# A change to a kernel

A Trainium2 kernel in raw Bass for eight cores. Each change is traced through the code before it is run; then its result is given, and at the end why.

## The inputs

The reference program's inputs, by name, type and shape, before any split over the cores:

~~~text
L0_attn_x: float32 [8, 2048, 1024]
L0_attn_W_kv: float32 [1024, 256]
L0_attn_g_kv: float32 [256]
L0_attn_W_kdec: float32 [256, 1024]
L0_attn_W_vdec: float32 [256, 1024]
L0_attn_W_q: float32 [1024, 512]
L0_attn_W_qdec: float32 [512, 1024]
L0_attn_W_krope: float32 [1024, 512]
L0_attn_W_qrope: float32 [512, 512]
L0_attn_W_o: float32 [1024, 1024]
L0_ffn_gate_w: float32 [8, 1024]
L0_ffn_beta: float32 [8]
L0_ffn_gate_proj_w: float32 [8, 1024, 2048]
L0_ffn_up_proj_w: float32 [8, 1024, 2048]
L0_ffn_down_proj_w: float32 [8, 2048, 1024]
L0_ffn_shared_gate_w: float32 [1, 1024, 2048]
L0_ffn_shared_up_w: float32 [1, 1024, 2048]
L0_ffn_shared_down_w: float32 [1, 2048, 1024]
L1_attn_time_mix_k: float32 [1024]
L1_attn_time_mix_v: float32 [1024]
L1_attn_time_mix_r: float32 [1024]
L1_attn_time_decay: float32 [1024]
L1_attn_time_first: float32 [1024]
L1_attn_Wk: float32 [1024, 1024]
L1_attn_Wv: float32 [1024, 1024]
L1_attn_Wr: float32 [1024, 1024]
L1_attn_Wo: float32 [1024, 1024]
L1_attn_ln_w: float32 [1024]
L1_attn_ln_b: float32 [1024]
L1_ffn_W1: float32 [1024, 4096]
L1_ffn_b1: float32 [4096]
L1_ffn_W2: float32 [4096, 1024]
L1_ffn_b2: float32 [1024]
~~~

## The kernel

This version passes the check below. Parts that the changes do not touch are left out, as marked.

~~~python
import numpy as np
import ml_dtypes
import concourse.bass as bass
import concourse.mybir as mybir
from concourse.bass_utils import run_bass_kernel_spmd
F32 = mybir.dt.float32
BF16 = mybir.dt.bfloat16
AF = mybir.ActivationFunctionType
ALU = mybir.AluOpType
AX = mybir.AxisListType.X
BF = ml_dtypes.bfloat16
T = 2048
NCORES = 8
QG = 512
NQG = T // QG
TC = 512
NTC = T // TC
NPOOL = 12
SHIFT = 10.0
NCH = 4
NPASS = 2
CPP = NCH // NPASS
ROWS = 8 * CPP * 128
NST = 2 * T // 128 + 7
NKEEP = 16
NWB = 4
I32 = mybir.dt.int32
U32 = mybir.dt.uint32
SCALE = float(1.0 / np.sqrt(96.0))
MIXK, MIXV, MIXR, DEC, FIRST, LNW, LNB = range(7)
def qs(qg):
    return slice(qg * QG, (qg + 1) * QG)
def ks(kt):
    return slice(kt * 128, (kt + 1) * 128)
def _fm(a):
    R = a.shape[0] // 128
    return np.ascontiguousarray(a.reshape(R, 128, a.shape[1]).transpose(1, 0, 2))
def _vec(a):
    R = a.shape[0] // 128
    return np.ascontiguousarray(a.reshape(R, 128).T)
# ... lines 41 to 109 left out
class Bump:
    def __init__(self, limit=229376, base=16544):
        self.pos = base
        self.peak = base
        self.limit = limit
    def alloc(self, nbytes):
        off = (self.pos + 31) & ~31
        self.pos = off + nbytes
        self.peak = max(self.peak, self.pos)
        assert self.pos <= self.limit, f"SBUF overflow: {self.pos} > {self.limit}"
        return off
    def mark(self):
        return self.pos
    def reset(self, mark):
        self.pos = mark
def sb(nc, lay, name, shape, dtype):
    n = 1
    for s in shape[1:]:
        n *= s
    nbytes = n * (2 if dtype == BF16 else 4)
    off = lay.alloc(nbytes)
    return nc.alloc_sbuf_tensor_at(name, list(shape), dtype, offset=off)
class NS:
    pass
def region(lay, at):
    r = Bump(lay.limit)
    r.pos = at
    return r
# ... lines 138 to 185 left out
    t.te = [sb(nc, lay, f"te{i}", [128, 8], F32) for i in range(4)]
# ... lines 187 to 209 left out
    t.x1 = [sb(nc, re, "x1a", [128, 4, 1024], F32)]
    t.atile = sb(nc, re, "atile", [128, 8, QG], BF16)
# ... lines 212 to 241 left out
    base = t.base = lay.mark()
# ... lines 243 to 326 left out
NEED = [n for n in dict.fromkeys(L0_INPUTS + L1_INPUTS) if n != "xtok"]
class Sems:
    def __init__(self, nc):
        self.nc = nc
        self.held = {}
    def __getitem__(self, name):
        if name not in self.held:
            self.held[name] = self.nc.alloc_semaphore(name=name)
        return self.held[name]
NCONST = 12
def sp_ln0(sp, t, s, aps, x_in, xtok):
    for name, dst in (("gate_wt", t.gate_wt), ("eye", t.eye), ("ones_sq", t.ones_sq),
                      ("tri", t.tri), ("ramps", t.ramps), ("beta", t.beta), ("gkv", t.gkv),
                      ("ones_row", t.ones_row), ("ones_bf", t.ones_bf),
                      ("ones256", t.ones256), ("mask2", t.mask2)):
        sp.dma_start(out=dst[:], in_=aps[name]).then_inc(s["const"], 16)
    for it in range(16):
        if it % 4 == 0:
            q = it // 4
            if q >= 2:
                sp.wait_ge(s["p_raw"], 4 * (q - 1))
            sp.dma_start(out=t.xf[q % 2][:], in_=x_in[:, :, qs(q)]).then_inc(s[f"xf{q % 2}"], 16)
        if it >= 4:
            sp.wait_ge(s["v_xn"], it - 3)
        sp.dma_start(out=t.xt[it % 4][:], in_=xtok[it]).then_inc(s[f"xt{it % 4}"], 16)
def zero_slots(sp, t, s, dram):
    sp.wait_ge(s["v_z"], 1)
    for j in range(0, NST, 3):
        sp.dma_start(out=dram["x_slots"][j * 128:(j + 3) * 128, :].rearrange(
            "(k p) f -> p k f", p=128), in_=t.zero[:]).then_inc(s["zero"], 16)
# ... lines 357 to 364 left out
    for it in range(17):
# ... lines 366 to 382 left out
    for it in range(17):
# ... lines 384 to 395 left out
def pe_ln0(te, t, s):
    te.wait_ge(s["const"], 16 * (NCONST - 1))
    te.wait_ge(s["v_k"], 2)
    for kc in range(8):
        last = te.matmul(t.pb[7][:, 0:8], t.ones_sq[:], t.gate_wt[:, kc, :],
                         start=(kc == 0), stop=(kc == 7))
    last.then_inc(s["p_ws"], 1)
    for it in range(16):
        q = it // 4
        te.wait_ge(s[f"xf{q % 2}"], 16 * (q // 2 + 1))
        for kc in range(8):
            last = te.matmul(t.pb[6][:, it * 8:it * 8 + 8], t.xf[q % 2][:, kc, ks(it % 4)],
                             t.gate_wt[:, kc, :], start=(kc == 0), stop=(kc == 7))
        last.then_inc(s["p_raw"], 1)
        te.wait_ge(s["v_xn"], it + 1)
        if it >= 2:
            te.wait_ge(s["s_xn"], it - 1)
        ps = t.pb[it % 2].bitcast(BF16)
        for kc in range(8):
            last = te.transpose(ps[:, ks(kc)], t.xn_tok[:, it, ks(kc)], t.eye_bf[:])
        last.then_inc(s["p_xt"], 1)
def over_tiles(row):
    return row.unsqueeze(1).broadcast_to([128, 16, 8])
def over_experts(col):
    return col.broadcast_to([128, 16, 8])
class Chain:
    def __init__(self, v, sem):
        self.v, self.sem, self.n = v, sem, 0
    def done(self, ins):
        ins.then_inc(self.sem, 1)
        self.n += 1
        self.v.wait_ge(self.sem, self.n)
N_MASK = 15
# ... lines 429 to 438 left out
    for it in range(16):
        last = v.max(out=t.m8[:, it, :], in_=t.lb[:, it, :])
    ch.done(last)
    for it in range(16):
# ... lines 443 to 454 left out
def act_route(a, t, s):
    a.wait_ge(s["v_rt"], 12)
    a.activation(t.prob[:], t.pl[:], AF.Sigmoid).then_inc(s["s_pr"], 1)
def pe_route(te, t, s):
    te.wait_ge(s["v_rt"], 12)
    m = t.msk[:].rearrange("p i e -> p (i e)")
    te.matmul(t.pb[6][:, 0:128], t.tri[:], m, start=True, stop=True)
    te.matmul(t.pb[7][:, 0:128], t.ones_sq[:], m, start=True, stop=True).then_inc(s["p_rt"], 1)
# ... lines 463 to 501 left out
def pool_scatter(g, t, s, dram):
    g.wait_ge(s["zero"], 16 * (NST // 3))
    g.wait_ge(s["v_xn"], 16)
    g.wait_ge(s["v_sl"], 1)
    for it in range(16):
        for k in range(2):
            g.indirect_dma_start(
                out=dram["x_slots"], out_offset=bass.IndirectOffsetOnAxis(
                    ap=t.slot[:, it, k:k + 1], axis=0),
                in_=t.xn_tok[:, it, :], in_offset=None).then_inc(s["scat"], 16)
N_CONV = 8 * NCH * 3
def convert(g, s, aps, dram, n):
    if n >= NCV:
        g.wait_ge(s[f"cv{n % NCV}"], 16 * (n // NCV))
    done = s[f"cv{n % NCV}"]
    p, m = n // (N_CONV // NPASS), n % (N_CONV // NPASS)
    rows = slice(m // 3 * 128, m // 3 * 128 + 128)
    if m % 3 < 2:
        cols = slice(m % 3 * 4096, m % 3 * 4096 + 4096)
        g.dma_start(out=dram[f"wgu{p}"][rows, cols], in_=aps["wgu"][p, rows, cols]).then_inc(done, 16)
    else:
        g.dma_start(out=dram[f"wdn{p}"][rows, :], in_=aps["wdn"][p, rows, :]).then_inc(done, 16)
def convert_half(g, s, aps, dram, k):
    n = N_WHOLE + k // 2
    if k >= 4:
        g.wait_ge(s[f"ch{k % 4}"], 16 * (k // 4))
    done = s[f"ch{k % 4}"]
    p, m = n // (N_CONV // NPASS), n % (N_CONV // NPASS)
    rows = slice(m // 3 * 128, m // 3 * 128 + 128)
    name, c0 = ("wgu", m % 3 * 4096) if m % 3 < 2 else ("wdn", 0)
    cols = slice(c0 + k % 2 * 2048, c0 + k % 2 * 2048 + 2048)
    g.dma_start(out=dram[f"{name}{p}"][rows, cols], in_=aps[name][p, rows, cols]).then_inc(done, 16)
def wait_converted(g, s, p):
    for i in range(NCV):
        g.wait_ge(s[f"cv{i}"], 16 * min(N_WHOLE, (p + 1) * N_CONV // NPASS) // NCV)
    if p == 1:
        for i in range(4):
            g.wait_ge(s[f"ch{i}"], 16 * (N_CONV - N_WHOLE) * 2 // 4)
NCV = 3
CV_SH, CV_LAT, CV_HEADS = 24, 8, 40
N_WHOLE = CV_SH + CV_LAT + CV_HEADS
def pe_shared(te, t, s):
    te.wait_ge(s["s_xn"], 16)
    for mc in range(16):
        te.wait_ge(s[f"sgu{mc % NWB}"], 32 * (mc // NWB + 1))
        for q in range(NQG):
            i = mc * NQG + q
            if i >= 2:
                te.wait_ge(s["s_sg"], i - 1)
            for kc in range(8):
                last = te.matmul(t.pb[q % 2][:], t.sg_sb[mc % NWB][:, kc, :],
                                 t.xn[:, kc, qs(q)], start=(kc == 0), stop=(kc == 7))
            last.then_inc(s["p_gu"], 1)
            if i >= 2:
                te.wait_ge(s["v_h"], i - 1)
            for kc in range(8):
                last = te.matmul(t.pb[2 + q % 2][:], t.su_sb[mc % NWB][:, kc, :],
                                 t.xn[:, kc, qs(q)], start=(kc == 0), stop=(kc == 7))
            last.then_inc(s["p_gu"], 1)
        if mc == 0:
            pe_route(te, t, s)
    te.wait_ge(s["sdw"], 16)
    te.wait_ge(s["v_h"], 64)
    for n in range(32):
        it, hf = n // 2, n % 2
        if n >= 2:
            te.wait_ge(s["v_ev"], n - 1)
        for mc in range(16):
            last = te.matmul(t.pb[4 + hf][:], t.hprime[:, mc, ks(it)],
                             t.sd_sb[:, mc, hf * 512:(hf + 1) * 512],
                             start=(mc == 0), stop=(mc == 15))
        last.then_inc(s["p_dn"], 1)
def act_shared(a, t, s):
    for i in range(16 * NQG):
        a.wait_ge(s["p_gu"], 2 * i + 1)
        if i >= 2:
            a.wait_ge(s["v_h"], i - 1)
        a.activation(t.sg[i % 2][:], t.pb[i % 2][:], AF.Silu).then_inc(s["s_sg"], 1)
# ... lines 580 to 593 left out
        it, hf = n // 2, n % 2
# ... lines 595 to 601 left out
def sp_shared(sp, t, s, aps, dram):
    sp.wait_ge(s["p_gu"], 128)
    sp.dma_start(out=t.cosT[:], in_=aps["cosT"]).then_inc(s["trig"], 16)
    sp.dma_start(out=t.sinT[:], in_=aps["sinT"]).then_inc(s["trig"], 16)
    for it in range(16):
        sp.wait_ge(s["v_ev"], 2 * it + 2)
        sp.dma_start(out=dram["shared"][it], in_=t.so[it % 2][:]).then_inc(s[f"so{it % 2}"], 16)
def load_shared(g, t, s, aps, mc):
    b = mc % NWB
    if mc >= NWB:
        g.wait_ge(s["p_gu"], 8 * (mc - NWB + 1))
    g.dma_start(out=t.sg_sb[b][:], in_=aps["sgw"][mc]).then_inc(s[f"sgu{b}"], 16)
    g.dma_start(out=t.su_sb[b][:], in_=aps["suw"][mc]).then_inc(s[f"sgu{b}"], 16)
def pool_shared(g, t, s, aps, dram):
    g.wait_ge(s["v_mv"], 10)
# ... lines 617 to 645 left out
def wait_stores(e, s):
    e.wait_ge(s["so0"], 16 * 8)
    e.wait_ge(s["so1"], 16 * 8)
def wait_shared(e, s):
    e.wait_ge(s["p_dn"], 32)
    e.wait_ge(s["v_ev"], 32)
    e.wait_ge(s["scat"], 16 * 32)
NE = 6
LAG = 2
U_DVE = {"q0": 0, "q1": 1, "q2": 2, "q3": 3, "r0": 4, "r1": 5, "kv0": 6, "kv1": 7,
         "r2": 8, "r3": 9, "r4": 10, "r5": 11, "r6": 12, "r7": 13}
U_PE = ["q0", "q1", "q2", "q3", "kv0", "kv1", "ms", "r0", "r1", "r2", "r3", "r4", "r5", "r6", "r7"]
def up_evicted(e, s, n):
    if n >= 60:
        i = n - 60
        e.wait_ge(s["d_v" if i % 2 == 0 else "a_v"], i // 2 + 1)
    elif U_PE[n % 15] == "ms":
        e.wait_ge(s["a_u"], 4 * (n // 15) + 3)
    else:
        e.wait_ge(s["d_u"], 14 * (n // 15) + U_DVE[U_PE[n % 15]] + 1)
# ... lines 666 to 694 left out
        kt, hf = i // 2, i % 2
# ... lines 696 to 701 left out
def v_dst(t, i):
    kt, hf = i // 2, i % 2
    cell = t.V[:, kt, 4 * hf:4 * hf + 4, :].rearrange("p a (k c) -> p a k c", k=3)
    return cell[:, :, 0:3:2, :]
def v_src(t, i):
    return t.pb[(60 + i) % 6].rearrange("p (a k c) -> p a k c", a=4, k=2)
# ... lines 708 to 725 left out
def dve_lat(v, t, s):
    wait_shared(v, s)
    v.wait_ge(s["trig"], 32)
    for q in range(NQG):
        for oc in range(4):
            v.wait_ge(s["p_u"], 15 * q + oc + 1)
            v.tensor_copy(t.q_c[:, oc, qs(q)], t.pb[(15 * q + oc) % 6]).then_inc(s["d_u"], 1)
        for j in range(8):
            n = 15 * q + 7 + j
# ... lines 735 to 744 left out
            dst, trig = (t.rp[i % 2], t.cosT) if j % 2 == 0 else (t.rr[i % 2], t.sinT)
            v.tensor_mul(dst[:], t.pb[n % 6], trig[:, qs(q)]).then_inc(s["d_u"], 1)
    for i in range(0, 32, 2):
        v.wait_ge(s["p_v"], i + 1)
        v.tensor_copy(v_dst(t, i), v_src(t, i)).then_inc(s["d_v"], 1)
def pool_lat(g, t, s, aps, dram):
# ... lines 751 to 753 left out
    for i in range(16):
# ... lines 755 to 759 left out
        g.wait_ge(s["d_u"], 14 * q + U_DVE[f"r{2 * quad + 1}"] + 1)
        g.tensor_add(t.rk[:, quad, qs(q)], t.rp[i % 2][:], t.rr[i % 2][:]).then_inc(s["g_rk"], 1)
        if i % 2 == 0:
            convert(g, s, aps, dram, CV_SH + i // 2)
def piece(g):
    h, r = g // 20, g % 20
    q = 0 if r < 2 else 1 if r < 6 else 2 if r < 12 else 3
    return h, q, r - q * (q + 1)
def tiles_of(q, i):
    if i < 2 * q:
        return [(2 * i, 0, 0), (2 * i + 1, 512, 0)]
    if i == 2 * q:
        return [(4 * q, 0, 0), (4 * q + 1, 512, 128)]
    return [(4 * q + 2, 0, 256), (4 * q + 3, 256, 384)]
def width(q, i):
    return 1024 if i < 2 * q else 896 if i == 2 * q else 384
def piece_end(a):
    q = a % 4
    return 20 * (a // 4) + (q + 1) * (q + 2)
def task_base(hp):
    return 24 * (hp // 2) + 16 * (hp % 2)
def n_tasks(hp):
    return 16 if hp % 2 == 0 else 8
def rope_task(hp, k):
    return (k // 2, k % 2) if hp % 2 == 0 and k < 8 else None
# ... lines 785 to 804 left out
def dve_task(v, t, s, hp, k):
# ... lines 806 to 809 left out
    if rope:
# ... lines 811 to 816 left out
        dst, trig = (t.rp[i % 2], t.cosT) if what == 0 else (t.rr[i % 2], t.sinT)
        v.tensor_mul(dst[:], ps, trig[:, qs(q)]).then_inc(s["d_t"], 1)
    else:
        c = k - (n_tasks(hp) - 8)
# ... lines 821 to 823 left out
        v.tensor_copy(dst[0:64, 0, qs(c % 4)], ps[0:64, :])
        v.tensor_copy(dst[0:64, 1, qs(c % 4)], ps[64:128, :]).then_inc(s["d_t"], 1)
def pool_task(g, t, s, hp, k):
    rope = rope_task(hp, k)
    if rope and rope[1] == 1:
        quad, q = hp // 2, rope[0]
        i = 4 * quad + q
        g.wait_ge(s["d_t"], task_base(hp) + k + 1)
        if quad >= 2:
            g.wait_ge(s["kq1"], 64 * (quad - 1))
        g.tensor_add(t.rq[:, quad % 2, qs(q)], t.rp[i % 2][:], t.rr[i % 2][:]).then_inc(s["g_rq"], 1)
def task_at(g):
    hp, r = g // 40 + 1, g % 40
    if hp < 8 and r % 2 == 1 and r // 2 < n_tasks(hp):
        return hp, r // 2
    return None
# ... lines 840 to 877 left out
def act_heads(a, t, s):
    for g in range(320):
        h, q, i = piece(g)
        w = width(q, i)
        a.wait_ge(s["p_sc"], g + 1)
        if g >= NE:
            a.wait_ge(s["p_av"], g - NE + 1)
        a.activation(t.expT[g % NE][:, 0:w], t.sc[g % 2][:, 0:w], AF.Exp, bias=t.neg10[:],
                     scale=SCALE).then_inc(s["s_ex"], 1)
# ... lines 887 to 907 left out
def pool_heads(g, t, s, aps, dram, top):
    for k in range(16):
        pool_task(g, t, s, 0, k)
    cv = CV_SH + CV_LAT
    for n in range(320):
        h, q, i = piece(n)
        if task_at(n):
            pool_task(g, t, s, *task_at(n))
        if i >= 2 * q:
            step = 512 if i == 2 * q else 256
            diag = t.expT[n % NE][:, 0:2 * step].rearrange("p (k c) -> p k c", k=2)[:, :, 0:128]
            g.wait_ge(s["s_ex"], n + 1)
            g.tensor_mul(diag, diag, t.mask2[:]).then_inc(s["g_mk"], 1)
        if (cv - CV_SH - CV_LAT) * 320 < CV_HEADS * (n + 1) - 1:
            convert(g, s, aps, dram, cv)
            cv += 1
        if n == 290:
            pool_first_weights(g, t, s, dram, top)
# ... lines 926 to 933 left out
        sp.dma_start(out=t.kT[hp % 2][64:96, hl, :], in_=t.rk[r:r + 32, hp // 2, :]).then_inc(sem, 16)
# ... lines 935 to 937 left out
        sp.dma_start(out=t.qT[hp % 2][64:96, hl, :],
                     in_=t.rq[r:r + 32, hp // 2 % 2, :]).then_inc(sem, 16)
def sp_heads(sp, t, s, dram):
    wait_stores(sp, s)
    sp_kq(sp, t, s, 0)
    for h in range(16):
        for q in range(NQG):
            a = 4 * h + q
            rows = slice(64 * (h % 2), 64 * (h % 2) + 64)
            sp.wait_ge(s["d_n"], a + 1)
            sp.dma_start(out=dram["aout"][rows, h // 2, qs(q)],
                         in_=t.ao[a % 4][rows, :]).then_inc(s[f"ao{a % 4}"], 16)
            if h % 2 == 0 and h < 14 and q == (0 if h // 2 % 2 == 0 else 2):
                sp_kq(sp, t, s, h // 2 + 1)
NT = NPASS * NST
N_STEP = NT * CPP
def wait_heads(e, s):
    for i in range(4):
        e.wait_ge(s[f"ao{i}"], 16 * 16)
def pe_turn(te, t, s, j):
    te.wait_ge(s[f"xs{j % 3}"], 16 * (j // 3 + 1))
    if j >= 1:
        te.wait_ge(s["d_xT"], j)
    ps = t.pb[4].bitcast(BF16)
    for kc in range(8):
        last = te.transpose(ps[:, ks(kc)], t.xs[j % 3][:, ks(kc)], t.eye_bf[:])
    last.then_inc(s["p_tx"], 1)
def pe_experts(te, t, s):
    wait_heads(te, s)
    pe_turn(te, t, s, 0)
    for n in range(N_STEP + 1):
# ... lines 969 to 987 left out
        if n < N_STEP:
# ... lines 989 to 991 left out
            last.then_inc(s["p_up2"], 1)
            if c == 0 and j + 1 < NT:
                pe_turn(te, t, s, j + 1)
        if n >= 1:
# ... lines 996 to 998 left out
            te.wait_ge(s[f"dn{c}"], 16 * (j + 1))
            if c == 0 and j >= 1:
                te.wait_ge(s["d_y"], 2 * j)
            for mt in range(4):
                for hf in range(2):
                    last = te.matmul(t.pb[6 + hf], t.hT[m % 2][:, mt, :],
                                     t.dn_sb[c][:, mt, hf * 512:(hf + 1) * 512],
                                     start=(c == 0 and mt == 0), stop=(c == CPP - 1 and mt == 3))
            last.then_inc(s["p_d"], 1)
def act_experts(a, t, s):
# ... lines 1009 to 1022 left out
def dve_turn(v, t, s, j):
    v.wait_ge(s["p_tx"], j + 1)
    if j >= 2:
        v.wait_ge(s["p_up2"], CPP * (j - 1))
    v.tensor_copy(t.xT[j % 2][:].rearrange("p c n -> p (c n)"),
                  t.pb[4].bitcast(BF16)).then_inc(s["d_xT"], 1)
def keeps(j):
    return j % NST < NKEEP
def y_no(j):
    return max(0, min(j, NST) - NKEEP) + max(0, j - NST)
def dve_y(v, t, s, j):
    v.wait_ge(s["p_d"], CPP * (j + 1))
    first = j < NST
    k = y_no(j)
    if not (first and keeps(j)):
        if k >= 2:
            v.wait_ge(s[f"yo{k % 2}"], 16 * (k // 2))
    if not first:
        if keeps(j):
            v.wait_ge(s["d_y"], 2 * (j - NST) + 2)
# ... lines 1043 to 1045 left out
    for hf in range(2):
# ... lines 1047 to 1053 left out
def dve_experts(v, t, s):
    wait_heads(v, s)
    dve_turn(v, t, s, 0)
    for n in range(N_STEP):
# ... lines 1058 to 1062 left out
        v.tensor_mul(t.h[n % 2][:], t.sge[n % 2][:], t.pb[2 + n % 2]).then_inc(s["d_h"], 1)
        if c == 0 and j + 1 < NT:
            dve_turn(v, t, s, j + 1)
        if c == 0 and j >= 1:
            dve_y(v, t, s, j - 1)
    dve_y(v, t, s, NT - 1)
def gather_gu(g, t, s, dram, j, c, top):
    if j >= 1:
        g.wait_ge(s["p_up2"], CPP * (j - 1) + c + 1)
    g.indirect_dma_start(
        out=t.gu_sb[c][:].rearrange("p a k m -> p (a k m)"), out_offset=None,
        in_=dram[f"wgu{j // NST}"],
        in_offset=bass.IndirectOffsetOnAxis(ap=t.widx[:, j % NST, c:c + 1], axis=0),
        bounds_check=top, oob_is_err=False).then_inc(s[f"gu{c}"], 16)
def gather_dn(g, t, s, dram, j, c, top):
    if j >= 1:
        g.wait_ge(s["p_d"], CPP * (j - 1) + c + 1)
    g.indirect_dma_start(
        out=t.dn_sb[c][:].rearrange("p m n -> p (m n)"), out_offset=None,
        in_=dram[f"wdn{j // NST}"],
        in_offset=bass.IndirectOffsetOnAxis(ap=t.widx[:, j % NST, c:c + 1], axis=0),
        bounds_check=top, oob_is_err=False).then_inc(s[f"dn{c}"], 16)
def pool_first_weights(g, t, s, dram, top):
    g.wait_ge(s["p_sc"], 280)
    g.wait_ge(s["p_t"], 96)
    g.wait_ge(s["d_t"], 96)
    g.wait_ge(s["g_rq"], 16)
    g.wait_ge(s["kq0"], 64 * 4)
    g.wait_ge(s["kq1"], 64 * 4)
    wait_converted(g, s, 0)
    for c in range(CPP):
        gather_gu(g, t, s, dram, 0, c, top)
    for c in range(CPP):
        gather_dn(g, t, s, dram, 0, c, top)
WLIST = (("wo", 8), ("w1", 32), ("wk", 8), ("wv", 8), ("wr", 8), ("wo1", 8), ("w2", 32))
N_WL = 104
WAT = {"wo": 0, "w1": 8, "wk": 40, "wv": 48, "wr": 56, "wo1": 64, "w2": 72}
def wsrc(aps, i):
    for name, n in WLIST:
        if i < n:
            return aps[name][i]
        i -= n
def pool_experts(g, t, s, aps, dram, top):
    wait_heads(g, s)
    n = 0
    i = 0
    for j in range(1, NT):
        if j == NST:
            wait_converted(g, s, 1)
        gather_gu(g, t, s, dram, j, 0, top)
        if j >= 2:
            gather_dn(g, t, s, dram, j - 1, 1, top)
        gather_gu(g, t, s, dram, j, 1, top)
        if n < 2 * (N_CONV - N_WHOLE):
            convert_half(g, s, aps, dram, n)
            n += 1
        elif j >= NST:
            for k in range(3):
                if i < N_WL:
                    if i >= 6:
                        g.wait_ge(s[f"wc{i % 6}"], 16 * (i // 6))
                    g.dma_start(out=dram["wl1"][i], in_=wsrc(aps, i)).then_inc(s[f"wc{i % 6}"], 16)
                    i += 1
        gather_dn(g, t, s, dram, j, 0, top)
        if n < 2 * (N_CONV - N_WHOLE):
            convert_half(g, s, aps, dram, n)
            n += 1
    gather_dn(g, t, s, dram, NT - 1, 1, top)
def sp_experts(sp, t, s, aps, xtok, dram):
    wait_heads(sp, s)
    sp.wait_ge(s["scat"], 16 * 32)
    for j in range(NT + 2):
        if j < NT:
            if j >= 3:
                sp.wait_ge(s["p_tx"], j - 2)
            sp.dma_start(out=t.xs[j % 3][:], in_=dram["x_slots"][ks(j % NST), :]).then_inc(s[f"xs{j % 3}"], 16)
            if j >= NST and not keeps(j):
                m = j - NST - NKEEP
                if m >= 2:
                    sp.wait_ge(s["d_y"], 2 * (j - 2) + 2)
                if m < 2:
                    sp.wait_ge(s["yo0"], 16 * ((y_no(NST) + 1) // 2))
                    sp.wait_ge(s["yo1"], 16 * (y_no(NST) // 2))
                sp.dma_start(out=t.yp[m % 2][:], in_=dram["y_part"][m]).then_inc(s[f"yp{m % 2}"], 16)
        i = j - 2
        if i >= 0 and not (i < NST and keeps(i)):
            k = y_no(i)
            dst = dram["y_part"][i - NKEEP] if i < NST else dram["y_slots"][ks(i - NST), :]
            sp.wait_ge(s["d_y"], 2 * (i + 1))
            sp.dma_start(out=dst, in_=t.y[k % 2][:]).then_inc(s[f"yo{k % 2}"], 16)
        if j == NT - 20:
            sp.dma_start(out=t.l1vecs[:], in_=aps["l1vecs"]).then_inc(s["l1c"], 16)
            sp.dma_start(out=t.b1[:], in_=aps["b1"]).then_inc(s["l1c"], 16)
            sp.dma_start(out=t.atile[:], in_=dram["aout"][:, :, qs(0)]).then_inc(s["l1c"], 16)
        if NT - 19 <= j < NT - 19 + N_EARLY:
            sp_weight(sp, t, s, dram, j - (NT - 19))
        if NT - 5 <= j < NT - 1:
            it = j - (NT - 5)
            sp.dma_start(out=t.x1[0][:, it, :], in_=xtok[it]).then_inc(s["l1c"], 16)
N_EARLY = 11
EARLY_LOADS = 16 * 7
H_FREE = 20
BANK_T = (0, 1, 4, 5, 2, 3, 6, 7)
def wait_experts(e, s):
    e.wait_ge(s["yo0"], 16 * ((y_no(NT) + 1) // 2))
    e.wait_ge(s["yo1"], 16 * (y_no(NT) // 2))
    e.wait_ge(s["p_d"], N_STEP)
def split(ci):
    return (16, 24) if ci == 0 else (8, 20)
def weight_stream():
    out = [("wo", 0, k) for k in range(16)]
    for ci in range(NTC):
        a, b = split(ci)
        out += [("w1", ci, k) for k in range(a)]
        out += [(kind, ci, k) for k in range(8) for kind in ("wk", "wv", "wr")]
        if ci + 1 < NTC:
            out += [("wo", ci + 1, k) for k in range(8)]
        out += [("w1", ci, k) for k in range(a, b)]
        if ci + 1 < NTC:
            out += [("wo", ci + 1, k) for k in range(8, 16)]
        out += [("w1", ci, k) for k in range(b, 32)]
        out += [("wo1", ci, k) for k in range(8)]
        out += [("w2", ci, k) for k in range(32)]
    return out
STREAM = weight_stream()
PLACE = {w: n for n, w in enumerate(STREAM)}
DONE = {"w1": ("p_w1", 32), "wk": ("p_k", 8), "wv": ("p_v1", 8), "wr": ("p_r", 8), "w2": ("p_w2", 32)}
def weight_used(e, s, n):
    kind, ci, k = STREAM[n]
    if kind == "wo":
        e.wait_ge(s["p_uo"], 8 * ci + 4 * (k // 8) + 4)
    elif kind == "wo1":
        e.wait_ge(s["p_y"], 8 * ci + 8)
    else:
        sem, per = DONE[kind]
        e.wait_ge(s[sem], per * ci + k + 1)
def sp_weight(sp, t, s, dram, n):
    kind, ci, k = STREAM[n]
    if n >= NPOOL:
        weight_used(sp, s, n - NPOOL)
    i = WAT[kind] + (k % 8 if kind == "wo" else k)
    sp.wait_ge(s[f"wc{i % 6}"], 16 * (i // 6 + 1))
    sp.dma_start(out=t.pool[n % NPOOL][:], in_=dram["wl1"][i]).then_inc(s[f"pw{n % NPOOL}"], 16)
def weight(te, t, s, kind, ci, k):
    n = PLACE[kind, ci, k]
    te.wait_ge(s[f"pw{n % NPOOL}"], 16 * (n // NPOOL + 1))
    return t.pool[n % NPOOL]
def half(hf):
    return slice(hf * 512, (hf + 1) * 512)
def pe_update(te, t, s, ci, pair):
    if pair == 0:
        te.wait_ge(*((s["l1c"], EARLY_LOADS) if ci == 0 else (s["at"], 16 * ci)))
    w = [weight(te, t, s, "wo", ci, 8 * pair + ic)[:].rearrange("p a b -> p (a b)") for ic in range(8)]
    for it in (2 * pair, 2 * pair + 1):
        if it >= 2:
            te.wait_ge(s["v_um"], 8 * ci + 2 * (it - 1))
        elif ci == 0:
            te.wait_ge(s["d_y"], 2 * NT)
            te.wait_ge(s["a_hT"], N_STEP)
        elif it == 0:
            te.wait_ge(s["a_h"], 32 * (ci - 1) + split(ci - 1)[0])
        else:
            te.wait_ge(s["v_sv"], 8 * ci)
        for hf in range(2):
            ps = t.pb[4 * (it % 2) + hf]
            for ic in range(8):
                last = te.matmul(ps, t.atile[:, ic, ks(it)], w[ic][:, half(hf)],
                                 start=(ic == 0), stop=(ic == 7))
            last.then_inc(s["p_uo"], 1)
def pe_turned(te, t, s, ci):
    for it in range(4):
# ... lines 1234 to 1243 left out
    for kc in range(8):
        if kc in (4, 5) and ci > 0:
            te.wait_ge(s["a_h"], 32 * ci)
        if kc >= 6:
            te.wait_ge(s["a_xe"], 4 * ci + kc - 3)
        for it in range(4):
            last = te.transpose(t.pb[BANK_T[kc]][:, ks(it)], t.xt_tok[:, it, ks(kc)], t.eye[:])
        last.then_inc(s["p_tf"], 1)
def pe_w1(te, t, s, ci, lo, hi):
    a = split(ci)[0]
    for oc in range(lo, hi):
        w = weight(te, t, s, "w1", ci, oc)
        if oc == 0:
            te.wait_ge(s["a_xe"], 4 * ci + 4)
# ... lines 1258 to 1261 left out
        elif oc == a:
            te.wait_ge(s["v_sk"], 8 * ci + 8)
        elif oc not in (1, a + 1):
            te.wait_ge(s["a_h"], 32 * ci + oc - 1)
        ps = t.pb[(0 if oc < a else 2) + oc % 2]
# ... lines 1267 to 1269 left out
def pe_kvr(te, t, s, ci):
    te.wait_ge(s["v_mx"], 8 * ci + 8)
    for oc in range(8):
        for kind, src, b, sem, free, old in (
                ("wk", t.mixk, 2, "p_k", "v_sk", 4), ("wv", t.mixv, 4, "p_v1", "v_sv", 6),
                ("wr", t.mixr, 6, "p_r", "a_sg", 8)):
            w = weight(te, t, s, kind, ci, oc)
            if oc >= 2:
                te.wait_ge(s[free], 8 * ci + oc - 1)
            elif oc == 0 and ci > 0:
                te.wait_ge(s["v_gb"], 8 * (ci - 1) + old)
            for kc in range(8):
# ... lines 1282 to 1284 left out
def pe_out(te, t, s, ci):
    w = [weight(te, t, s, "wo1", ci, kc)[:].rearrange("p a b -> p (a b)") for kc in range(8)]
    te.wait_ge(s["v_rk"], 8 * ci + 8)
    for n in range(8):
        it, hf = n // 2, n % 2
        if n >= 2:
            te.wait_ge(s["a_y"], 8 * ci + n - 1)
        elif ci + 1 < NTC:
            te.wait_ge(s["a_xk"], 8 * (ci + 1) + 3 + n)
        for kc in range(8):
            last = te.matmul(t.pb[4 + hf], t.rkv[:, kc, ks(it)], w[kc][:, half(hf)],
                             start=(kc == 0), stop=(kc == 7))
        last.then_inc(s["p_y"], 1)
    for hf in range(2):
        if hf == 0:
            te.wait_ge(s["a_h"], 32 * ci + 32)
            if ci + 1 < NTC:
                te.wait_ge(s["a_xk"], 8 * (ci + 1) + 6)
        else:
            te.wait_ge(s["a_y"], 8 * ci + 8)
            if ci + 1 < NTC:
                te.wait_ge(s["a_xk"], 8 * (ci + 1) + 8)
        for k in range(16):
            w2 = weight(te, t, s, "w2", ci, 16 * hf + k)[:].rearrange("p a b -> p (a b)")
            for i in range(2):
                ic = 2 * k + i
                for it in range(4):
                    last = te.matmul(t.pb[4 * hf + it], t.h1[:, ic, ks(it)], w2[:, half(i)],
                                     start=(ic == 0), stop=(ic == 31))
            last.then_inc(s["p_w2"], 1)
def pe_l1(te, t, s):
    pe_update(te, t, s, 0, 0)
    pe_update(te, t, s, 0, 1)
    pe_turned(te, t, s, 0)
    for ci in range(NTC):
        a, b = split(ci)
        more = ci + 1 < NTC
        pe_w1(te, t, s, ci, 0, a)
        pe_kvr(te, t, s, ci)
# ... lines 1324 to 1332 left out
def act_gate(a, t, s, ci, it):
    a.wait_ge(s["v_cb"], 2 * (4 * ci + it) + 2)
    a.activation(t.yb[it % 2][:], t.yb[it % 2][:], AF.Silu).then_inc(s["a_su"], 1)
def act_var(a, t, s, ci):
    p = ci % 2
    a.wait_ge(s["v_mv"], 16 + 4 * ci + 4)
    a.activation(t.ln1[p][:], t.mv1[p][:, :, 1], AF.Ln, bias=t.eps5[:],
                 scale=1.0).then_inc(s["a_ln"], 1)
    a.wait_ge(s["a_ln"], 4 * ci + 1)
    a.activation(t.rs1[p][:], t.ln1[p][:], AF.Exp, scale=-0.5).then_inc(s["a_ln"], 1)
def act_var2(a, t, s, ci):
    p = ci % 2
    a.wait_ge(s["v_ls"], 4 * ci + 3)
    a.activation(t.ln2[p][:], t.v2[p][:], AF.Ln, bias=t.eps5[:], scale=1.0).then_inc(s["a_ln"], 1)
    a.wait_ge(s["a_ln"], 4 * ci + 3)
    a.activation(t.rs2[p][:], t.ln2[p][:], AF.Exp, scale=-0.5).then_inc(s["a_ln"], 1)
def act_norm(a, t, s, ci, it):
    p = ci % 2
    a.wait_ge(s["v_ls"], 4 * ci + 2)
    if it == 0 and ci >= 2:
        a.wait_ge(s["v_o"], 8 * (ci - 1))
    a.activation(t.xn_bf[:, it, :], t.x1[p][:, it, :], AF.Identity, bias=t.nmr[p][:, it:it + 1],
                 scale=t.rs1[p][:, it:it + 1]).then_inc(s["a_xb"], 1)
def act_turned(a, t, s, ci):
    for it in range(4):
        a.wait_ge(s["p_tb"], 4 * ci + it + 1)
        a.copy(t.xnb[:, :, ks(it)],
               t.pb[6 + it % 2].bitcast(BF16).rearrange("p (c n) -> p c n", c=8)).then_inc(s["a_xe"], 1)
def act_xt(a, t, s, ci, kc):
    w, b = t.l1vecs[:, LNW, kc:kc + 1], t.l1vecs[:, LNB, kc:kc + 1]
    x, ps = t.xtk[kc % 4], t.pb[BANK_T[kc]]
    if ci > 0:
        a.wait_ge(s["a_xk"], 8 * (ci - 1) + kc + 1)
    if kc >= 4 or ci > 0:
        a.wait_ge(s["v_mx"], 8 * ci + kc - 3)
    a.copy(x[:, 0:1], t.carry_x[ci % 2][:, kc:kc + 1])
    a.wait_ge(s["p_tf"], 8 * ci + kc + 1)
    a.activation(x[:, 1:TC + 1], ps, AF.Identity, bias=b, scale=w)
    a.activation(t.carry_x[1 - ci % 2][:, kc:kc + 1], ps[:, TC - 1:TC], AF.Identity, bias=b,
                 scale=w).then_inc(s["a_xk"], 1)
def act_relu(a, t, s, ci, oc):
    b = (0 if oc < split(ci)[0] else 2) + oc % 2
    a.wait_ge(s["p_w1"], 32 * ci + oc + 1)
    a.activation(t.h1[:, oc, :], t.pb[b], AF.Relu, bias=t.b1[:, oc:oc + 1],
                 scale=1.0).then_inc(s["a_h"], 1)
def act_l1(a, t, s):
# ... lines 1379 to 1382 left out
    for it in range(4):
# ... lines 1384 to 1386 left out
    for it in range(4):
# ... lines 1388 to 1391 left out
    for ci in range(NTC):
# ... lines 1393 to 1419 left out
        if more:
            act_turned(a, t, s, ci + 1)
            for kc in range(4):
                act_xt(a, t, s, ci + 1, kc)
        a.wait_ge(s["v_o"], 8 * ci)
        for n in range(8):
            it, hf = n // 2, n % 2
# ... lines 1427 to 1435 left out
def dve_combine(v, t, s, ci, it):
    b, m = it % 2, 4 * ci + it
    n = 16 * (m // 2 + 1)
    v.wait_ge(s[f"ya{b}"], n)
    v.wait_ge(s[f"sh{b}"], n)
    v.scalar_tensor_tensor(t.sh[b][:], t.ya[b][:], t.prob[:, m, 0:1], t.sh[b][:],
                           ALU.mult, ALU.add).then_inc(s["v_cb"], 1)
    v.wait_ge(s["v_cb"], 2 * m + 1)
    v.wait_ge(s[f"yb{b}"], n)
    v.scalar_tensor_tensor(t.yb[b][:], t.yb[b][:], t.prob[:, m, 1:2], t.sh[b][:],
                           ALU.mult, ALU.add).then_inc(s["v_cb"], 1)
def dve_update(v, t, s, ci, it):
    b, p, m = it % 2, ci % 2, 4 * ci + it
    x = t.x1[p]
    v.wait_ge(s["a_su"], m + 1)
    for hf in range(2):
        v.wait_ge(s["p_uo"], 2 * m + hf + 1)
        v.tensor_mul(t.yb[b][:, half(hf)], t.yb[b][:, half(hf)],
                     t.pb[4 * (it % 2) + hf]).then_inc(s["v_um"], 1)
    v.wait_ge(s["v_um"], 2 * m + 2)
    if ci > 0:
        v.wait_ge(s["xu"], 64 * ci)
    v.tensor_add(x[:, it, :], x[:, it, :], t.yb[b][:]).then_inc(s["v_x1"], 1)
    v.wait_ge(s["v_x1"], m + 1)
    for hf in range(2):
        last = v.bn_stats(out=t.st1[b][:, hf, :], in_=x[:, it, half(hf)])
    last.then_inc(s["v_st"], 1)
    v.wait_ge(s["v_st"], 16 + m + 1)
    v.bn_aggr(out=t.mv1[p][:, it, :], in_=t.st1[b][:]).then_inc(s["v_mv"], 1)
def dve_norm(v, t, s, ci):
# ... lines 1466 to 1476 left out
    for it in range(4):
        v.tensor_scalar(t.xt_tok[:, it, :], t.x1[p][:, it, :], t.mv1[p][:, it, 0:1],
                        t.rr1[p][:, it:it + 1], ALU.subtract, ALU.mult).then_inc(s["v_xt"], 1)
def dve_mixes(v, t, s, ci):
# ... lines 1481 to 1495 left out
def dve_receive(v, t, s, ci, oc):
    v.wait_ge(s["a_sg"], 8 * ci + oc + 1)
    v.wait_ge(s["v_sv"], 8 * ci + oc + 1)
    v.tensor_mul(t.rkv[:, oc, :], t.sk[oc % 2][:], t.R[oc % 2][:]).then_inc(s["v_rk"], 1)
# ... lines 1500 to 1521 left out
def dve_gated(v, t, s, ci, n):
    v.wait_ge(s["a_g"], 8 * ci + n + 1)
    v.tensor_mul(t.g[n % 4][:], t.g[n % 4][:], t.s1[:, n % 4, half(n // 4)]).then_inc(s["v_gm"], 1)
def dve_result(v, t, s, ci, n):
    x = t.x1[ci % 2][:, n % 4, half(n // 4)]
    v.wait_ge(s["v_gm"], 8 * ci + n + 1)
    v.tensor_add(x, x, t.g[n % 4][:]).then_inc(s["v_o"], 1)
def dve_out(v, t, s, ci):
    p = ci % 2
    for it in range(4):
        v.wait_ge(s["a_y"], 8 * ci + 2 * it + 2)
        v.scalar_tensor_tensor(t.s1[:, it, :], t.x1[p][:, it, :], t.rs1[p][:, it:it + 1],
                               t.s1[:, it, :], ALU.mult, ALU.add).then_inc(s["v_s"], 1)
    v.wait_ge(s["v_s"], 4 * ci + 4)
    for hf in range(2):
        v.wait_ge(s["p_w2"], 32 * ci + 16 * (hf + 1))
        if ci > 0 or hf > 0:
            v.wait_ge(s["v_o"], 8 * ci + 4 * hf)
        for it in range(4):
            v.tensor_add(t.g[it][:], t.pb[4 * hf + it], t.b2[:, half(hf)]).then_inc(s["v_gb"], 1)
        for it in range(5):
            if it < 4:
# ... lines 1544 to 1546 left out
def dve_l1(v, t, s):
# ... lines 1548 to 1562 left out
    v.wait_ge(s["b2"], 16)
    for ci in range(NTC):
        if ci + 1 < NTC:
            dve_combine(v, t, s, ci + 1, 0)
            dve_combine(v, t, s, ci + 1, 1)
        dve_kvr(v, t, s, ci)
        if ci + 1 < NTC:
            dve_update(v, t, s, ci + 1, 0)
            dve_update(v, t, s, ci + 1, 1)
# ... lines 1572 to 1575 left out
            dve_norm(v, t, s, ci + 1)
            dve_mixes(v, t, s, ci + 1)
        dve_out(v, t, s, ci)
def load_sh(e, t, s, dram, m):
    if m >= 2:
        e.wait_ge(s["v_cb"], 2 * (m - 2) + 2)
    e.dma_start(out=t.sh[m % 2][:], in_=dram["shared"][m]).then_inc(s[f"sh{m % 2}"], 16)
def gather_y(g, t, s, dram, m, k):
    b = m % 2
    if m >= 2:
        g.wait_ge(*((s["v_cb"], 2 * (m - 2) + 1) if k == 0 else (s["v_x1"], m - 1)))
    dst, name = ((t.ya[b], f"ya{b}"), (t.yb[b], f"yb{b}"))[k]
    g.indirect_dma_start(
        out=dst[:], out_offset=None, in_=dram["y_slots"],
        in_offset=bass.IndirectOffsetOnAxis(ap=t.slot[:, m, k:k + 1], axis=0)).then_inc(s[name], 16)
def sp_l1(sp, t, s, aps, dram):
    wait_experts(sp, s)
    sp.dma_start(out=t.b2[:], in_=aps["b2"]).then_inc(s["b2"], 16)
    for n in range(N_EARLY, len(STREAM)):
        sp_weight(sp, t, s, dram, n)
def pool_l1(g, t, s, xtok, out, dram):
    wait_experts(g, s)
    for m in range(4):
        for k in range(2):
            gather_y(g, t, s, dram, m, k)
        load_sh(g, t, s, dram, m)
    for ci in range(NTC):
        if ci + 1 < NTC:
            g.wait_ge(s["p_uo"], 8 * (ci + 1))
            g.dma_start(out=t.atile[:], in_=dram["aout"][:, :, qs(ci + 1)]).then_inc(s["at"], 16)
            if ci >= 1:
                g.wait_ge(s["out"], 128 * ci)
            for it in range(4):
                m = 4 * (ci + 1) + it
                g.dma_start(out=t.x1[(ci + 1) % 2][:, it, :], in_=xtok[m]).then_inc(s["xu"], 16)
            for it in range(4):
                m = 4 * (ci + 1) + it
                for k in range(2):
                    gather_y(g, t, s, dram, m, k)
                load_sh(g, t, s, dram, m)
        for n in range(8):
            it, hf = n % 4, n // 4
            g.wait_ge(s["v_o"], 8 * ci + n + 1)
            g.dma_start(out=out[4 * ci + it][:, half(hf)],
                        in_=t.x1[ci % 2][:, it, half(hf)]).then_inc(s["out"], 16)
def tensor_program(te, t, s):
    pe_ln0(te, t, s)
    pe_shared(te, t, s)
    pe_lat(te, t, s)
    pe_heads(te, t, s)
    pe_experts(te, t, s)
    pe_l1(te, t, s)
def scalar_program(a, t, s):
    act_ln0(a, t, s)
    act_route(a, t, s)
    act_shared(a, t, s)
    act_lat(a, t, s)
    act_heads(a, t, s)
    act_experts(a, t, s)
    act_l1(a, t, s)
def vector_program(v, t, s):
    ch = Chain(v, s["v_rt"])
    dve_ln0(v, t, s)
    dve_route_a(v, t, s, ch)
    dve_shared(v, t, s, ch)
    dve_lat(v, t, s)
    dve_heads(v, t, s)
    dve_experts(v, t, s)
    dve_l1(v, t, s)
def gpsimd_program(g, t, s, aps, xtok, out, dram):
    pool_shared(g, t, s, aps, dram)
    pool_lat(g, t, s, aps, dram)
    top = g.to_reg(ROWS - 1)
    pool_heads(g, t, s, aps, dram, top)
    pool_experts(g, t, s, aps, dram, top)
    pool_l1(g, t, s, xtok, out, dram)
def sync_program(sp, t, s, aps, x_in, xtok, dram):
    sp_ln0(sp, t, s, aps, x_in, xtok)
    zero_slots(sp, t, s, dram)
    sp_shared(sp, t, s, aps, dram)
    sp_heads(sp, t, s, dram)
    sp_experts(sp, t, s, aps, xtok, dram)
    sp_l1(sp, t, s, aps, dram)
    sp.wait_ge(s["out"], 128 * NTC)
def build_program(packed, const):
    nc = bass.Bass("TRN2", target_bir_lowering=False)
    x_in = nc.dram_tensor("x", [128, 8, T], F32, kind="ExternalInput").ap()
    xtok = nc.dram_tensor("xtok", [16, 128, 1024], F32, kind="ExternalInput").ap()
    out = nc.dram_tensor("out", [16, 128, 1024], F32, kind="ExternalOutput").ap()
    aps = {}
    for nm in NEED:
        a = packed[nm] if nm in packed else const[nm]
        aps[nm] = nc.dram_tensor(nm, list(a.shape), BF16 if a.dtype == BF else F32,
                                 kind="ExternalInput").ap()
    dram = {
        "x_slots": nc.dram_tensor("x_slots", [NST * 128, 1024], BF16, kind="Internal").ap(),
        "y_slots": nc.dram_tensor("y_slots", [NST * 128, 1024], F32, kind="Internal").ap(),
        "shared": nc.dram_tensor("shared", [16, 128, 1024], F32, kind="Internal").ap(),
        "y_part": nc.dram_tensor("y_part", [NST - NKEEP, 128, 1024], F32, kind="Internal").ap(),
        "wgu0": nc.dram_tensor("wgu_bf0", [ROWS, 8192], BF16, kind="Internal").ap(),
        "wgu1": nc.dram_tensor("wgu_bf1", [ROWS, 8192], BF16, kind="Internal").ap(),
        "wdn0": nc.dram_tensor("wdn_bf0", [ROWS, 4096], BF16, kind="Internal").ap(),
        "wdn1": nc.dram_tensor("wdn_bf1", [ROWS, 4096], BF16, kind="Internal").ap(),
        "aout": nc.dram_tensor("aout", [128, 8, T], BF16, kind="Internal").ap(),
        "wl1": nc.dram_tensor("wl1", [N_WL, 128, 8, 128], BF16, kind="Internal").ap(),
    }
    lay = Bump()
    t = NS()
    alloc_all(nc, lay, t)
    ps = nc.alloc_psum_tensor("ps", [128, 8 * QG], F32)
    t.pb = [ps[:, i * QG:(i + 1) * QG] for i in range(8)]
    t.sc = [ps[:, 0:1024], ps[:, 1024:2048]]
    t.acc = [t.pb[4], t.pb[5]]
    s = Sems(nc)
    with nc.Block() as block:
        @block.sync
        def _(e):
            sync_program(e, t, s, aps, x_in, xtok, dram)
        @block.tensor
        def _(e):
            tensor_program(e, t, s)
        @block.vector
        def _(e):
            vector_program(e, t, s)
        @block.scalar
        def _(e):
            scalar_program(e, t, s)
        @block.gpsimd
        def _(e):
            gpsimd_program(e, t, s, aps, xtok, out, dram)
    return nc
def kernel(**inputs):
# ... lines 1708 to 1714 left out
    for b in range(NCORES):
        m = {"x": xs[b], "xtok": np.ascontiguousarray(x[b]).reshape(16, 128, 1024)}
        for nm in NEED:
            m[nm] = packed[nm] if nm in packed else const[nm]
# ... lines 1719 to 1725 left out
~~~

## The check

Each version is built for the chip and then run in the instruction-level simulator with its race detector on. The run must end, and the outputs must be finite and agree with the reference within bounds. A version can fail by a data race, a semaphore race, a deadlock, NaN or inf, wrong values, a read of memory that it has not written, or a refusal by the build. The simulator fills memory that was never written with NaN and refuses most reads of bytes that still belong to an earlier tile.

## Change 1, to the kernel above

~~~diff
--- before.py
+++ after.py
@@ -1094,14 +1094,6 @@
         gather_gu(g, t, s, dram, 0, c, top)
     for c in range(CPP):
         gather_dn(g, t, s, dram, 0, c, top)
-WLIST = (("wo", 8), ("w1", 32), ("wk", 8), ("wv", 8), ("wr", 8), ("wo1", 8), ("w2", 32))
-N_WL = 104
-WAT = {"wo": 0, "w1": 8, "wk": 40, "wv": 48, "wr": 56, "wo1": 64, "w2": 72}
-def wsrc(aps, i):
-    for name, n in WLIST:
-        if i < n:
-            return aps[name][i]
-        i -= n
 def pool_experts(g, t, s, aps, dram, top):
     wait_heads(g, s)
     n = 0
@@ -1117,12 +1109,13 @@
             convert_half(g, s, aps, dram, n)
             n += 1
         elif j >= NST:
-            for k in range(3):
-                if i < N_WL:
-                    if i >= 6:
-                        g.wait_ge(s[f"wc{i % 6}"], 16 * (i // 6))
-                    g.dma_start(out=dram["wl1"][i], in_=wsrc(aps, i)).then_inc(s[f"wc{i % 6}"], 16)
-                    i += 1
+            for kind, k in TABLED[i:i + (2 if j == NST else 1)]:
+                if i >= 2:
+                    g.wait_ge(s[f"wc{i % 2}"], 16 * (i // 2))
+                g.dma_start(out=dram["wl1"][WAT[kind] + k], in_=aps[kind][k]).then_inc(s[f"wc{i % 2}"], 16)
+                i += 1
+            if NT - 19 <= j < NT - 19 + N_EARLY:
+                cast_weight(g, t, s, aps, j - (NT - 19))
         gather_dn(g, t, s, dram, j, 0, top)
         if n < 2 * (N_CONV - N_WHOLE):
             convert_half(g, s, aps, dram, n)
@@ -1154,8 +1147,6 @@
             sp.dma_start(out=t.l1vecs[:], in_=aps["l1vecs"]).then_inc(s["l1c"], 16)
             sp.dma_start(out=t.b1[:], in_=aps["b1"]).then_inc(s["l1c"], 16)
             sp.dma_start(out=t.atile[:], in_=dram["aout"][:, :, qs(0)]).then_inc(s["l1c"], 16)
-        if NT - 19 <= j < NT - 19 + N_EARLY:
-            sp_weight(sp, t, s, dram, j - (NT - 19))
         if NT - 5 <= j < NT - 1:
             it = j - (NT - 5)
             sp.dma_start(out=t.x1[0][:, it, :], in_=xtok[it]).then_inc(s["l1c"], 16)
@@ -1170,7 +1161,7 @@
 def split(ci):
     return (16, 24) if ci == 0 else (8, 20)
 def weight_stream():
-    out = [("wo", 0, k) for k in range(16)]
+    out = [("wo", 0, k) for k in range(8)]
     for ci in range(NTC):
         a, b = split(ci)
         out += [("w1", ci, k) for k in range(a)]
@@ -1187,32 +1178,74 @@
 STREAM = weight_stream()
 PLACE = {w: n for n, w in enumerate(STREAM)}
 DONE = {"w1": ("p_w1", 32), "wk": ("p_k", 8), "wv": ("p_v1", 8), "wr": ("p_r", 8), "w2": ("p_w2", 32)}
+N_WL = 104
+WAT = {"wo": 0, "w1": 8, "wk": 40, "wv": 48, "wr": 56, "wo1": 64, "w2": 72}
+TABLED = [("wo1", k) for k in range(8)] + [("w2", k) for k in range(32)]
+def row(n):
+    kind, ci, k = STREAM[n]
+    return WAT[kind] + (k % 8 if kind == "wo" else k)
+CAST = {}
+for _n, (_kind, _ci, _k) in enumerate(STREAM):
+    if _kind not in ("wo1", "w2") and row(_n) not in CAST:
+        CAST[row(_n)] = _n
+CAST_NO = {n: c for c, n in enumerate(CAST.values())}
+CAST_SEM = [(f"ch{i}", 192) for i in range(4)] + [(f"sgu{i}", 128) for i in range(4)]
 def weight_used(e, s, n):
     kind, ci, k = STREAM[n]
     if kind == "wo":
-        e.wait_ge(s["p_uo"], 8 * ci + 4 * (k // 8) + 4)
+        e.wait_ge(s["p_uo"], 8 if ci == 0 else 8 * ci + 4 * (k // 8) + 4)
     elif kind == "wo1":
         e.wait_ge(s["p_y"], 8 * ci + 8)
     else:
         sem, per = DONE[kind]
         e.wait_ge(s[sem], per * ci + k + 1)
+def cast_done(e, s, c):
+    name, base = CAST_SEM[c % 8]
+    e.wait_ge(s[name], base + 16 * (c // 8 + 1))
+def row_stored(e, s, c):
+    e.wait_ge(s[f"ws{c % 4}"], 16 * (c // 4 + 1))
+def place_free(e, s, n):
+    if n >= NPOOL:
+        weight_used(e, s, n - NPOOL)
+        if n - NPOOL in CAST_NO:
+            row_stored(e, s, CAST_NO[n - NPOOL])
+def cast_weight(g, t, s, aps, n):
+    kind, ci, k = STREAM[n]
+    c = CAST_NO[n]
+    place_free(g, s, n)
+    if c >= 8:
+        cast_done(g, s, c - 8)
+    g.dma_start(out=t.pool[n % NPOOL][:], in_=aps[kind][k]).then_inc(s[CAST_SEM[c % 8][0]], 16)
 def sp_weight(sp, t, s, dram, n):
+    if n in CAST_NO:
+        c = CAST_NO[n]
+        cast_done(sp, s, c)
+        if c >= 4:
+            row_stored(sp, s, c - 4)
+        sp.dma_start(out=dram["wl1"][row(n)], in_=t.pool[n % NPOOL][:]).then_inc(s[f"ws{c % 4}"], 16)
+        return
+    place_free(sp, s, n)
     kind, ci, k = STREAM[n]
-    if n >= NPOOL:
-        weight_used(sp, s, n - NPOOL)
-    i = WAT[kind] + (k % 8 if kind == "wo" else k)
-    sp.wait_ge(s[f"wc{i % 6}"], 16 * (i // 6 + 1))
-    sp.dma_start(out=t.pool[n % NPOOL][:], in_=dram["wl1"][i]).then_inc(s[f"pw{n % NPOOL}"], 16)
+    if (kind, k) in TABLED:
+        i = TABLED.index((kind, k))
+        sp.wait_ge(s[f"wc{i % 2}"], 16 * (i // 2 + 1))
+    else:
+        row_stored(sp, s, CAST_NO[CAST[row(n)]])
+    sp.dma_start(out=t.pool[n % NPOOL][:], in_=dram["wl1"][row(n)]).then_inc(s[f"pw{n % NPOOL}"], 16)
 def weight(te, t, s, kind, ci, k):
     n = PLACE[kind, ci, k]
-    te.wait_ge(s[f"pw{n % NPOOL}"], 16 * (n // NPOOL + 1))
+    if n in CAST_NO:
+        cast_done(te, s, CAST_NO[n])
+    else:
+        before = [m for m in range(n % NPOOL, n + 1, NPOOL) if m not in CAST_NO]
+        te.wait_ge(s[f"pw{n % NPOOL}"], 16 * len(before))
     return t.pool[n % NPOOL]
 def half(hf):
     return slice(hf * 512, (hf + 1) * 512)
 def pe_update(te, t, s, ci, pair):
     if pair == 0:
         te.wait_ge(*((s["l1c"], EARLY_LOADS) if ci == 0 else (s["at"], 16 * ci)))
-    w = [weight(te, t, s, "wo", ci, 8 * pair + ic)[:].rearrange("p a b -> p (a b)") for ic in range(8)]
+    w = [weight(te, t, s, "wo", ci, (8 * pair if ci else 0) + ic)[:].rearrange("p a b -> p (a b)") for ic in range(8)]
     for it in (2 * pair, 2 * pair + 1):
         if it >= 2:
             te.wait_ge(s["v_um"], 8 * ci + 2 * (it - 1))
@@ -1591,33 +1624,45 @@
 def sp_l1(sp, t, s, aps, dram):
     wait_experts(sp, s)
     sp.dma_start(out=t.b2[:], in_=aps["b2"]).then_inc(s["b2"], 16)
-    for n in range(N_EARLY, len(STREAM)):
+    for n in range(len(STREAM)):
         sp_weight(sp, t, s, dram, n)
-def pool_l1(g, t, s, xtok, out, dram):
-    wait_experts(g, s)
-    for m in range(4):
+def load_tokens(g, t, s, xtok, dram, ci):
+    g.wait_ge(s["p_uo"], 8 * ci)
+    g.dma_start(out=t.atile[:], in_=dram["aout"][:, :, qs(ci)]).then_inc(s["at"], 16)
+    if ci >= 2:
+        g.wait_ge(s["out"], 128 * (ci - 1))
+    for it in range(4):
+        g.dma_start(out=t.x1[ci % 2][:, it, :], in_=xtok[4 * ci + it]).then_inc(s["xu"], 16)
+def load_outputs(g, t, s, dram, ci, pair):
+    for m in (4 * ci + 2 * pair, 4 * ci + 2 * pair + 1):
         for k in range(2):
             gather_y(g, t, s, dram, m, k)
         load_sh(g, t, s, dram, m)
+def store_out(g, t, s, out, ci):
+    for n in range(8):
+        it, hf = n % 4, n // 4
+        g.wait_ge(s["v_o"], 8 * ci + n + 1)
+        g.dma_start(out=out[4 * ci + it][:, half(hf)],
+                    in_=t.x1[ci % 2][:, it, half(hf)]).then_inc(s["out"], 16)
+def pool_l1(g, t, s, aps, xtok, out, dram):
+    wait_experts(g, s)
+    load_outputs(g, t, s, dram, 0, 0)
+    load_outputs(g, t, s, dram, 0, 1)
+    for n in sorted(CAST_NO):
+        if n >= N_EARLY:
+            cast_weight(g, t, s, aps, n)
+        if STREAM[n] == ("w1", 0, 12):
+            load_outputs(g, t, s, dram, 1, 0)
+        if STREAM[n] == ("wk", 0, 2):
+            load_tokens(g, t, s, xtok, dram, 1)
+    load_outputs(g, t, s, dram, 1, 1)
     for ci in range(NTC):
-        if ci + 1 < NTC:
-            g.wait_ge(s["p_uo"], 8 * (ci + 1))
-            g.dma_start(out=t.atile[:], in_=dram["aout"][:, :, qs(ci + 1)]).then_inc(s["at"], 16)
-            if ci >= 1:
-                g.wait_ge(s["out"], 128 * ci)
-            for it in range(4):
-                m = 4 * (ci + 1) + it
-                g.dma_start(out=t.x1[(ci + 1) % 2][:, it, :], in_=xtok[m]).then_inc(s["xu"], 16)
-            for it in range(4):
-                m = 4 * (ci + 1) + it
-                for k in range(2):
-                    gather_y(g, t, s, dram, m, k)
-                load_sh(g, t, s, dram, m)
-        for n in range(8):
-            it, hf = n % 4, n // 4
-            g.wait_ge(s["v_o"], 8 * ci + n + 1)
-            g.dma_start(out=out[4 * ci + it][:, half(hf)],
-                        in_=t.x1[ci % 2][:, it, half(hf)]).then_inc(s["out"], 16)
+        if ci + 2 < NTC:
+            load_outputs(g, t, s, dram, ci + 2, 0)
+        store_out(g, t, s, out, ci)
+        if ci + 2 < NTC:
+            load_tokens(g, t, s, xtok, dram, ci + 2)
+            load_outputs(g, t, s, dram, ci + 2, 1)
 def tensor_program(te, t, s):
     pe_ln0(te, t, s)
     pe_shared(te, t, s)
@@ -1648,7 +1693,7 @@
     top = g.to_reg(ROWS - 1)
     pool_heads(g, t, s, aps, dram, top)
     pool_experts(g, t, s, aps, dram, top)
-    pool_l1(g, t, s, xtok, out, dram)
+    pool_l1(g, t, s, aps, xtok, out, dram)
 def sync_program(sp, t, s, aps, x_in, xtok, dram):
     sp_ln0(sp, t, s, aps, x_in, xtok)
     zero_slots(sp, t, s, dram)
@@ -1676,8 +1721,8 @@
         "wgu1": nc.dram_tensor("wgu_bf1", [ROWS, 8192], BF16, kind="Internal").ap(),
         "wdn0": nc.dram_tensor("wdn_bf0", [ROWS, 4096], BF16, kind="Internal").ap(),
         "wdn1": nc.dram_tensor("wdn_bf1", [ROWS, 4096], BF16, kind="Internal").ap(),
+        "wl1": nc.dram_tensor("wl1", [N_WL, 128, 8, 128], BF16, kind="Internal").ap(),
         "aout": nc.dram_tensor("aout", [128, 8, T], BF16, kind="Internal").ap(),
-        "wl1": nc.dram_tensor("wl1", [N_WL, 128, 8, 128], BF16, kind="Internal").ap(),
     }
     lay = Bump()
     t = NS()
~~~

### Trace

1. Hunks in order.
- `WLIST`, `wsrc` go; `N_WL`, `WAT` move down.
- `pool_experts`: the 104-row table fill on six `wc` becomes 40 `TABLED` rows on two `wc`, plus `cast_weight` for n=0..10 into `t.pool`.
- `sp_experts`: its early `sp_weight` calls go.
- `weight_stream`: chunk 0 has 8 `wo`, not 16.
- New: `row`, `CAST`, `CAST_NO`, `CAST_SEM` (reusing `ch0-3` at 192 and `sgu0-3` at 128), `cast_done`, `row_stored` (`ws0-3`), `place_free`; `sp_weight` and `weight` rewritten; `pe_update` reuses 8 `wo` for both pairs.
- `sp_l1` starts at n=0; `pool_l1` reordered with `load_tokens`, `load_outputs`, `store_out`.
- `pool_l1` takes `aps`; `wl1` is declared earlier.

2. Constants. NST = 32+7 = 39, NT = 78. `TABLED` has 40 rows; j runs 39..77, which is 39 trips, two rows on the first: 2+38 = 40. `convert_half` reaches n=48 at j=24, so the `elif` arm is open from j=39. Wait before row i: `wc{i%2} >= 16*(i//2)`, so one DMA per semaphore is in flight. SP reads row i after `16*(i//2+1)`: row 39 needs wc1 at 320, and wc1 gets 20 increments. All rows are written before SP reads them.

3. Stream for chunk 0: n 0-7 wo, 8-23 w1 0..15, 24-47 wk/wv/wr, 48-55 wo of chunk 1 (k 0..7), 56-63 w1 16..23, 64-71 wo (k 8..15), 72-79 w1 24..31, 80-87 wo1, 88-119 w2. `CAST` holds 8+32+24 = 64 rows: n 0..47 are c 0..47, 56..63 are c 48..55, 72..79 are c 56..63. `aps["wo"][k]` has k at most 7, within its 8 rows.

4. Can the reused semaphores be met by old increments? `convert_half` makes 48 halves, 12 per `ch`: 192, the base. `wait_converted(g, s, 1)` at j=39 makes Pool wait for 192 on each before j=59. `sgu{b}`: 4 loads of 2x16 = 128, the base. PE waits for 128 in `pe_shared` and Pool later waits on `p_sc` 280, which PE increments after that, so old increments and waits precede the first cast. Cast c waits for c-8, so each value has one source. Closed. Semaphore names: four `wc` fewer, four `ws` more.

5. Is the cast legal? `g.dma_start` from fp32 `aps` into bf16 `t.pool`: the Trainium skill ties a casting DMA to the GpSimd queue, which is the one used. SP's store to `wl1` is bf16 to bf16, so HWDGE is fine. Shapes are those of the former `wl1` row on both sides.

6. Do the early casts land on live bytes? The allocation of `t.pool` is left out. The former writer, SP at j=59, had waited `d_y` at 2*57+2 = 116. Pool at j=59 has passed `gather_dn(58, 1)`, which waits `p_d` 2*57+2 = 116; PE's matmuls for j=57 waited `d_y` 114, covering `dve_y` through 56. If the kept partials of pass 1 were under the pool, their last read is `dve_y(54)`, `d_y` 110. That is ordered, through PE. Pool has also done `wait_heads`. Slot 11 is still written only after `wait_experts`.

7. Slot reuse. Cast n=12: `weight_used(0)` waits `p_uo` 8, which is both pairs of chunk 0, the ones that now share the 8 `wo` tiles; plus `row_stored(0)`. n=20: `p_w1` 1 and c=8 stored. n=60: n-12=48 is `("wo",1,0)`, `p_uo` 12, not a cast, so no store to wait for. n=79: 67 is `("wo",1,11)`, `p_uo` 16. SP's n=68 follows the cast n=56: `p_w1` 17 and ws0 at 16*13. No writer reaches a slot with a reader outstanding.

8. PE's read. For a cast, `cast_done`; otherwise `pw` at 16 times the number of non-cast loads in that slot up to n. Slot 0: n=48 is the first non-cast (0, 12, 24, 36 are casts), so 16; n=60 and 72 are casts; n=84 is 32. SP issues exactly those, and each load is consumed before the next in its slot. Matches.

9. `wl1` rows in DRAM: written by SP after `cast_done`, re-read by SP after `row_stored(CAST_NO[CAST[row(n)]])`. SP waits `row_stored(c - 4)` before store c, so each `ws` level names one store. Row 0 for n=48 waits c=0. Closed.

10. Does Pool block itself? `load_outputs(0, 1)` for m=3 needs `v_x1` 2, hence `p_uo` 4; PE's wo tiles were cast in the expert phase. `load_outputs(1, 0)` after n=20 needs `v_x1` 3 and 4, which follow `p_uo` 8. DVE blocks in `dve_combine(.., 1, 0)` before `dve_kvr(0)`; its loads are issued at n=20, before any cast that needs kvr progress (n=36 waits on 24). `load_tokens(1)` after n=30 needs only `p_uo` 8.

11. Suspicion: n=76..79 wait `p_uo` 16, which is `pe_update(1, 1)`, yet `load_outputs(1, 1)` comes after the loop. PE for it=2 and it=3 waits `v_um` 10 and 12, the products of it=0 and it=1 (m=4, 5), whose outputs and `x1` are loaded. The matmul reads `atile` and weights, not `yb`. So 16 is reachable without m=6, 7. PE reaches it after w1 23, needing relus up to about 22; where ACT places `act_gate` for m=6 is in left-out lines of `act_l1`, so that order is not confirmed.

12. SP against Pool: SP n=56 waits the cast of 56, which waits use of 44; SP already issued 48..55. Pool n=60 waits `p_uo` 12, which needs those eight. Pool n=72 waits `row_stored(52)`, SP's n=60, which precedes 64..71. No cycle.

13. Later chunks. ci=0: `load_outputs(2, 0)` waits `v_x1` 7, 8 (m=6, 7 were loaded), then `store_out(0)`, then `load_tokens(2)` with `p_uo` 16 and `out` 128 before overwriting `x1[0]`; then m=10 waits `v_x1` 9. ci=1: `load_outputs(3, 0)` waits `v_x1` 11, its inputs loaded in the previous trip; `load_tokens(3)` waits `out` 256 for `x1[1]`. ci=2, 3 only store; `out` ends at 512. `xu` 64 is waited by DVE before `v_o` 8, hence before the next group's increments; `at` likewise before `p_uo` 16.

14. Names: the removed `wsrc` and `WLIST` have no printed user left. `l1c` still gets 7 DMAs.

15. No fault found on the printed lines. The riskiest access is the Pool cast into `t.pool` during the experts, closed by `gather_dn`'s `p_d` wait with PE's `d_y` wait; the remaining doubt is a slot cycle through the unseen ACT order of step 11. The forecast is a pass.

Verdict before the run: it passes the check (chance of passing: 80 in 100).

### Result

The version passed the check. It also gave the right result on a Trainium2 chip.

## Why change 1 passed

A near version deadlocked:

~~~text
DeadlockException: Deadlock detected!
simulate(): machine quiescent with 5 timeline(s) still parked — deadlock:
  Core 0: SP is stuck at I-1277 (EventSemaphore, just before kernel.py:1235): wc1 (Sem170) is 304 and must be >= 320. Everything found on this core that adds to it has run; PL I-26257 (DMACopy, kernel.py:1116) is the last in program order.
  Core 0: PE is stuck at I-14804 (EventSemaphore, just before kernel.py:1346): pw11 (Sem168) is 64 and must be >= 80. SP I-1278 (DMACopy, kernel.py:1235) would add 16, but comes 1 instruction after I-1277, where SP is stuck; 26 more instructions would add to it.
[cut]
~~~

From that version to this one:

~~~diff
--- before.py
+++ after.py
@@ -1110,8 +1110,7 @@
             n += 1
         elif j >= NST:
-            if i < len(TABLED):
+            for kind, k in TABLED[i:i + (2 if j == NST else 1)]:
                 if i >= 2:
                     g.wait_ge(s[f"wc{i % 2}"], 16 * (i // 2))
-                kind, k = TABLED[i]
                 g.dma_start(out=dram["wl1"][WAT[kind] + k], in_=aps[kind][k]).then_inc(s[f"wc{i % 2}"], 16)
                 i += 1
~~~

The tightest place is the count of `wl1` table rows that Pool casts during the experts. `TABLED` has 8 + 32 = 40 rows. The `elif` arm is open only for j = 39 to 77, because NST = 39 and NT = 78, and the 48 `convert_half` calls are used up by j = 24. That gives 39 trips. `TABLED[i:i + (2 if j == NST else 1)]` takes two rows on the first trip, so 2 + 38 = 40 rows are written.

The near version took one row a trip and wrote rows 0 to 38. Row 39, `("w2", 31)`, had no writer. The odd rows 1 to 37 give `wc1` 19 increments, 304. `sp_weight` waits for `16 * (39 // 2 + 1)` = 320 before it loads that row.

The message prints both numbers, and says everything found that adds to `wc1` had run, the last being Pool's `DMACopy` I-26257. The load that SP is stuck before, I-1278, is n = 119, slot 11. The non-cast loads of slot 11 up to there are n = 71, 83, 95, 107 and 119, so PE waits for `pw11` at 80 and has 64, as printed.

The rule comes from the code: a `wait_ge` passes only if the increments issued reach its level. The message confirms it.

The trace in hindsight. Step 2 decided it: 39 trips, 2 + 38 = 40 rows, `wc1` at 320 from 20 increments. That is the count the near version missed by one. Step 15 named another place, the cast into `t.pool`, as the riskiest access; its waits are as quoted.



The run settles the doubt left open in step 11: the order of ACT's `act_gate` for m = 6, which rests on left-out lines of `act_l1`, closes no slot cycle. Step 6 rested on the left-out allocation of `t.pool`; the pass shows no race there in the simulator, and the chip gave the right result.

To carry over. When a table that later waits depend on is filled a few rows per loop trip, count the trips on which that arm is open, and compare rows issued with the highest semaphore level any reader waits for.
